# A change to a kernel

A Trainium2 kernel in raw Bass. Each change is traced through the code before it is run; then its result is given, and at the end why.

## The inputs

From the reference program:

~~~python
kernel_name = 'mk_macaron_d2_jaxref_r4_8c5c6d'
~~~

The reference program's inputs, by name, type and shape:

~~~text
L0_attn_x: float32 [8, 512, 256]
L0_attn_wq: float32 [256, 256]
L0_attn_wk: float32 [256, 256]
L0_attn_wv: float32 [256, 256]
L0_attn_in_proj_w: float32 [768, 256]
L0_attn_in_proj_b: float32 [768]
L0_attn_out_w: float32 [256, 256]
L0_attn_out_b: float32 [256]
L0_ffn_Wg: float32 [256, 8]
L0_ffn_W1: float32 [8, 256, 1024]
L0_ffn_b1: float32 [8, 1024]
L0_ffn_W2: float32 [8, 1024, 256]
L0_ffn_b2: float32 [8, 256]
L1_attn_w_q: float32 [16, 256, 64]
L1_attn_w_k: float32 [16, 256, 64]
L1_attn_w_v: float32 [16, 256, 64]
L1_attn_w_o: float32 [1024, 256]
L1_ffn_gate_w: float32 [16, 256]
L1_ffn_w1: float32 [16, 256, 128]
L1_ffn_w2: float32 [16, 128, 256]
L1_ffn_w3: float32 [16, 256, 128]
L1_ffn_ws1: float32 [256, 256]
L1_ffn_ws2: float32 [256, 256]
L1_ffn_ws3: float32 [256, 256]
~~~

## The kernel

This version passes the check below. Parts that the changes do not touch are left out, as marked.

~~~python
import concourse.bass as bass
from concourse import mybir
from contextlib import ExitStack
import numpy as np
F32 = mybir.dt.float32
F32R = mybir.dt.float32r
BF16 = mybir.dt.bfloat16
I32 = mybir.dt.int32
ALU = mybir.AluOpType
ACT = mybir.ActivationFunctionType
AX = mybir.AxisListType
ds = bass.ds
P = 128
TOK, D = 4096, 256
NT = TOK // P
KC = D // P
GT = 4
GTOK = GT * P
# ... lines 19 to 21 left out
E0, CAP, FF = 8, 1024, 1024
FC = FF // P
CC = CAP // P
SEG = P // E0
ROUNDS, WAYS, HOT = 14, 3, 8
ROW = D + E0
# ... lines 28 to 30 left out
        self.eng, self.sem, self.base, self.n = eng, sem, 0, 0
# ... lines 32 to 49 left out
        last = dve.bn_stats(stats[:, t], xs[:, t])
# ... lines 51 to 90 left out
    def sem(self, name):
        return self.nc.alloc_semaphore(name=f"{self.tag}_{name}")
def ffn0_route(nc, tag, x_in, x_out, rows, wg, const, idx):
    with ExitStack() as ctx:
        pool = Pools(nc, ctx, tag)
        sb, ps, sem = pool.sb, pool.ps, pool.sem
# ... lines 97 to 102 left out
        wg_sb = sb("wg", [P, KC, E0])
        logit = sb("logit", [P, E0, NT])
        gate = sb("gate", [P, NT, E0])
# ... lines 106 to 116 left out
        slot_i, col_i, row_i = (sb(n, [P, 2, E0, SEG], I32) for n in ("slot_i", "col_i", "row_i"))
        col_f = sb("col_f", [P, 2, E0, SEG])
        iota8 = sb("iota8", [P, CC])
        iota_b = sb("iota_b", [P, P], BF16)
        row_b = sb("row_b", [P, 2, E0, SEG], BF16)
        hot_c = sb("hot_c", [P, 2 * E0 * SEG, CC])
        ids = sb("ids", [P, 2 * E0 * SEG, 2 * CC], BF16)
# ... lines 124 to 126 left out
        minus_row = sb("minus_row", [P, 2, E0, SEG])
        id_sb = sb("id_sb", [P, E0, 2 * CC])
        tp = ps("tp", [P, 2, 2, 512])
        lg = ps("lg", [P, NT, E0])
        lt = ps("lt", [P, 512])
        sm = ps("sm", [P, 512])
        idp = ps("idp", [P, E0, 2 * CC])
# ... lines 134 to 147 left out
        before = const[:, C_TRI:C_TRI + P]
        CHUNKS = ((0, 2), (2, 5), (5, NG))
        block = ctx.enter_context(nc.Block())
        GROUPS = [(e, h, s0) for e in range(E0) for h in range(2) for s0 in range(0, SEG, HOT)]
# ... lines 152 to 179 left out
        def _(act):
            for g in range(NG):
# ... lines 182 to 184 left out
                for k in range(KC):
                    last = act.activation(xT[:, g % 2, k], tp[:, g % 2, k], ACT.Copy)
# ... lines 187 to 190 left out
            act.activation(gate[:], gate[:], ACT.Copy, scale=0.5).then_inc(gate_ready, 1)
            act.wait_ge(rows_ready, 1)
            for n, (e, h, s0) in enumerate(by_act):
# ... lines 194 to 202 left out
                act.activation(hot_a[:, n % 2], away[:], ACT.Relu, scale=-1.0, bias=const[:, C_POW:C_POW + 1]).then_inc(act_hot, 1)
        @block.tensor
        def _(pe):
# ... lines 206 to 234 left out
            pe.matmul(sm[:, 128:129], const[0:1, C_POW:C_POW + 1].to_broadcast([1, P]),
# ... lines 236 to 247 left out
            def place_ids(group, rows):
                e, h, s0 = group
                for n in range(HOT):
                    col = h * E0 * SEG + e * SEG + s0 + n
# ... lines 252 to 264 left out
        def _(dve):
# ... lines 266 to 313 left out
            st.link(dve.scalar_tensor_tensor(cand[:], ways, units[:, 0:1], lo[:].to_broadcast([P, WAYS]), ALU.mult, ALU.add))
            base = st.n
            with dve.Fori(0, ROUNDS) as i:
# ... lines 317 to 321 left out
                st.link(dve.tensor_scalar(got[:], sm[:, 0:WAYS], CAP - 0.5, None, ALU.is_ge, ALU.add, accum_out=many[:]))
                st.link(dve.scalar_tensor_tensor(lo[:], many[:], units[:, ds(i, 1)], lo[:], ALU.mult, ALU.add))
                st.link(dve.scalar_tensor_tensor(cand[:], ways, units[:, ds(i + 1, 1)], lo[:].to_broadcast([P, WAYS]),
                                                 ALU.mult, ALU.add))
            st.enter(ROUNDS * 3 + base)
            st.link(dve.tensor_scalar(high[:], lo[:], units[:, ROUNDS - 1:ROUNDS], None, ALU.add))
            st.mark(dve.tensor_scalar(over[:], lk[:], high[:], None, ALU.is_ge))
            st.mark(dve.tensor_scalar(ge[:], lk[:], lo[:], None, ALU.is_ge))
            st.wait()
            st.link(dve.tensor_tensor(tie[:], ge[:], over[:], ALU.subtract))
            st.mark(dve.tensor_tensor_scan(pre_over[:], over[:], over[:], 0.0, ALU.add, ALU.bypass))
            st.link(dve.tensor_tensor_scan(pre_tie[:], tie[:], tie[:], 0.0, ALU.add, ALU.bypass))
            dve.tensor_copy(tot2[:, 0:1], pre_over[:, 2 * P - 1:2 * P])
            dve.tensor_copy(tot2[:, 1:2], pre_tie[:, 2 * P - 1:2 * P]).then_inc(dve_for_pe, 1)
            dve.wait_ge(pe_done, 4)
            st.link(dve.tensor_copy(offs[:], sm[:, 0:4]))
            st.link(dve.tensor_tensor(off_tie[:], offs[:, 1:2], offs[:, 2:3], ALU.add))
            st.mark(dve.scalar_tensor_tensor(pre_over[:], pre_over[:], offs[:, 0:1], over[:], ALU.add, ALU.mult))
            st.link(dve.scalar_tensor_tensor(pre_tie[:], pre_tie[:], off_tie[:], tie[:], ALU.add, ALU.mult))
            dve.tensor_tensor(place[:], pre_over[:], pre_tie[:], ALU.add).then_inc(dve_for_pe, 1)
            dve.wait_ge(pe_done, 5)
            flat = lambda a: a[:].rearrange("p h e s -> p (h e s)")
            st.link(dve.tensor_scalar(flat(slot_i), lt[:, 0:2 * P], -1.0, None, ALU.add))
            st.mark(dve.tensor_scalar(flat(col_i), flat(slot_i), 7, None, ALU.arith_shift_right))
            st.link(dve.tensor_scalar(flat(row_i), flat(slot_i), 127, None, ALU.bitwise_and))
            st.mark(dve.tensor_copy(flat(col_f), flat(col_i)))
            dve.tensor_copy(flat(row_b), flat(row_i))
            dve.tensor_scalar(flat(minus_row), flat(row_i), -1.0, None, ALU.mult).then_inc(rows_ready, 1)
            st.mark(dve.tensor_copy(iota8[:], const[:, C_IOTA:C_IOTA + CC]))
            st.link(dve.tensor_copy(iota_b[:], const[:, C_IOTA:C_IOTA + P]))
            n_col = 2 * E0 * SEG
            st.link(dve.tensor_tensor(hot_c[:], flat(col_f).unsqueeze(2).to_broadcast([P, n_col, CC]),
                                      iota8[:].unsqueeze(1).to_broadcast([P, n_col, CC]), ALU.is_equal))
            st.mark(dve.tensor_scalar(ids[:, :, 0:CC], hot_c[:], const[:, C_PART:C_PART + 1], None, ALU.mult))
            for h in range(2):
                tiles = const[:, C_TILE:C_TILE + NT].rearrange("p (s h) -> p h s", h=2)[:, h]
                hv = lambda a: a.rearrange("p (h e s) c -> p h e s c", h=2, e=E0)[:, h]
                for e in range(E0):
                    last = dve.tensor_tensor(hv(ids[:, :, CC:2 * CC])[:, e], hv(hot_c[:])[:, e],
                                      tiles.unsqueeze(2).to_broadcast([P, SEG, CC]), ALU.mult)
            last.then_inc(dve_for_pe, 1)
            for n, group in enumerate(by_dve):
                if n >= 2:
                    dve.wait_ge(hot_used, n - 1)
                e, h, s0 = group
                each = row_b[:, h, e, s0:s0 + HOT].unsqueeze(2).to_broadcast([P, HOT, P])
                dve.tensor_tensor(hot_r[:, n % 2], iota_b[:].unsqueeze(1).to_broadcast([P, HOT, P]), each,
                                  ALU.is_equal).then_inc(hot_ready, 1)
            dve.wait_ge(hot_used, len(by_dve))
            dve.wait_ge(act_used, len(by_act))
            st.link(dve.tensor_copy(id_sb[:], idp[:]))
            dve.scalar_tensor_tensor(idx[:], id_sb[:, :, CC:2 * CC], float(P), id_sb[:, :, 0:CC],
                                     ALU.mult, ALU.add)
def ffn0_experts(nc, tag, rows, x_out, w1, b1, w2, b2, const, idx):
    with ExitStack() as ctx:
        pool = Pools(nc, ctx, tag)
        sb, ps, sem = pool.sb, pool.ps, pool.sem
        HALF = CAP // GTOK
        N = HALF * FC
        LAG, RING = 2, 4
        WCOL = KC * FF + FC * D
        PAIRS = CC // 2
        SPLIT_AT = (2, 3, 4, 5, 7, 9, 11, 13)
        TURN_AT = (8, 10, 12, 14)
        WS = len(SPLIT_AT)
        WP = WCOL // WS
        raw = sb("raw", [P, 2, WCOL])
        w_hi, w_lo = sb("w_hi", [P, 2, WCOL], F32R), sb("w_lo", [P, 2, WCOL], F32R)
        b1_sb = sb("b1", [P, 2, FC])
        b2_sb = sb("b2", [P, E0, D])
        xg = sb("xg", [P, CC, ROW])
        gates = sb("gates", [P, 2, CC])
        x_hi, x_lo = sb("x_hi", [P, 2, KC, CAP], F32R), sb("x_lo", [P, 2, KC, CAP], F32R)
        hid = sb("hid", [P, 2, GTOK])
        h_hi, h_lo = sb("h_hi", [P, RING, GTOK], F32R), sb("h_lo", [P, RING, GTOK], F32R)
        y = sb("y", [P, HALF, GT, D])
        h_ps = ps("h_ps", [P, 2, 512])
        t_ps = ps("t_ps", [P, 2, 512])
        o_ps = ps("o_ps", [P, HALF, GT, D])
        b1_in = [sem("b1_in0"), sem("b1_in1")]
# ... lines 402 to 407 stand in the diff
        w2_done, y_sum, y_ready, added = sem("w2_done"), sem("y_sum"), sem("y_ready"), [sem("added0"), sem("added1")]
        w1v = w1.rearrange("e (k p) f -> e p k f", p=P)
        w2v = w2.rearrange("e (f p) d -> e p f d", p=P)
        ident = const[:, C_ID:C_ID + P]
        block = ctx.enter_context(nc.Block())
        def w1_of(part, b, k, f):
            return part[:, b, k * FF + f * P:k * FF + (f + 1) * P]
        def w2_of(part, b, f):
            return part[:, b, KC * FF + f * D:KC * FF + (f + 1) * D]
        def loads_of(e, b):
            return 16 * (e // 2 + 1) if isinstance(e, int) else e * 8 + (8 if b else 16)
        def later(e):
            return not isinstance(e, int) or e > 0
        def over_experts(eng, body):
            body(0, 0, True)
            with eng.Fori(0, E0 // 2 - 1) as i:
                body(i * 2 + 1, 1, True)
                body(i * 2 + 2, 0, True)
            body(E0 - 1, 1, False)
        @block.sync
        def _(sp):
            def weights(e, b):
                sp.dma_start(raw[:, b, 0:KC * FF].rearrange("p (k f) -> p k f", k=KC), w1v[e]).then_inc(w_in[b], 16)
                sp.dma_start(raw[:, b, KC * FF:WCOL].rearrange("p (f d) -> p f d", f=FC), w2v[e]).then_inc(w_in[b], 16)
            def bias(e, b):
                sp.dma_start(b1_sb[:, b], b1[e]).then_inc(b1_in[b], 16)
            weights(0, 0)
            bias(0, 0)
            sp.dma_start(b2_sb[:], b2.rearrange("(o e) d -> o e d", o=1).to_broadcast([P, E0, D])).then_inc(b2_in, 16)
            weights(1, 1)
            bias(1, 1)
            for e in range(2, E0):
                sp.wait_ge(w_lo_done, (e - 1) * WS)
                weights(e, e % 2)
                if e > 2:
                    sp.wait_ge(hid_ready, (e - 2) * N)
                    bias(e - 1, (e - 1) % 2)
            sp.wait_ge(hid_ready, (E0 - 2) * N)
            bias(E0 - 1, (E0 - 1) % 2)
        @block.gpsimd
        def _(gp):
            def gather(e):
                for c in range(CC):
                    gp.indirect_dma_start(out=xg[:, c], out_offset=None, in_=rows,
                                          in_offset=bass.IndirectOffsetOnAxis(ap=idx[:, e, c:c + 1], axis=0)).then_inc(gathered[c // 2], 16)
            def gather_next(e):
                gp.wait_ge(t_ready, e * PAIRS)
# ... lines 455 to 466 stand in the diff
            gather_next(1)
            for e in range(E0):
                scatter(e, 0)
                if e + 2 < E0:
                    gather_next(e + 2)
                scatter(e, 1)
            for g in range(HALF):
                gp.wait_ge(added[g], E0 * 16 * GT)
        @block.tensor
        def _(pe):
            def transposes(e, j):
                pe.wait_ge(gathered[j], e * 32 + 32)
                if j >= 2 or later(e):
                    pe.wait_ge(x_lo_done, e * PAIRS + (j - 1))
                for c in range(2):
                    for k in range(KC):
                        last = pe.transpose(t_ps[:, j % 2, (k * 2 + c) * P:(k * 2 + c + 1) * P],
                                            xg[:, 2 * j + c, k * P:(k + 1) * P], ident)
                last.then_inc(t_ready, 1)
            def up(e, b, n):
                g, f = divmod(n, FC)
                if f == 0:
                    pe.wait_ge(x_lo_done, e * PAIRS + PAIRS // HALF * (g + 1))
                if n == 0:
                    pe.wait_ge(w_lo_done, e * WS + WS)
                if n >= 2 or later(e):
                    pe.wait_ge(hid_ready, e * N + (n - 1))
                for k in range(KC):
                    cols = slice(g * GTOK, (g + 1) * GTOK)
                    last = mm3(pe, h_ps[:, n % 2], w1_of(w_hi, b, k, f), w1_of(w_lo, b, k, f),
                               x_hi[:, b, k, cols], x_lo[:, b, k, cols], k == 0, k == KC - 1)
# ... lines 498 to 503 stand in the diff
                for t in range(GT):
# ... lines 505 to 511 stand in the diff
                    if n >= LAG:
                        down(e, b, n - LAG)
                    elif later(e):
                        down(e - 1, 1 - b, N + n - LAG)
                    if isinstance(e, int) and e == 0 and n in (0, 2):
                        transposes(0, 2 + n // 2)
                    if more and n in TURN_AT:
                        transposes(e + 1, TURN_AT.index(n))
            for j in range(PAIRS // HALF):
                transposes(0, j)
            over_experts(pe, body)
            for n in range(N - LAG, N):
                down(E0 - 1, 1, n)
        @block.scalar
        def _(act):
            def split_w(e, b, m):
                if m == 0:
                    act.wait_ge(w_in[b], 2 * loads_of(e, b))
                    if not isinstance(e, int) or e > 1:
                        act.wait_ge(w2_done, (e - 1) * N)
                cols = slice(m * WP, (m + 1) * WP)
                act.activation(w_hi[:, b, cols], raw[:, b, cols], ACT.Copy).then_inc(w_hi_done, 1)
            def split_x(e, b, j):
                act.wait_ge(t_ready, e * PAIRS + (j + 1))
                act.activation(x_hi[:, b, :, j * 2 * P:(j + 1) * 2 * P], t_ps[:, j % 2].rearrange("p (k c) -> p k c", k=KC),
                               ACT.Copy).then_inc(x_hi_done, 1)
            def scale_y(e, b, g):
                act.wait_ge(y_sum, e * HALF + (g + 1))
                for t in range(GT):
                    last = act.activation(y[:, g, t], y[:, g, t], ACT.Copy, scale=gates[:, b, g * GT + t:g * GT + t + 1])
                last.then_inc(y_ready, 1)
            def body(e, b, more):
                act.wait_ge(b1_in[b], loads_of(e, b))
                for n in range(N):
                    act.wait_ge(h_ready, e * N + (n + 1))
                    if n >= 2 or later(e):
                        act.wait_ge(hid_lo, e * N + (n - 1))
                    f = n % FC
                    act.activation(hid[:, n % 2], h_ps[:, n % 2], ACT.Gelu, bias=b1_sb[:, b, f:f + 1]).then_inc(hid_ready, 1)
                    act.wait_ge(hid_ready, e * N + (n + 1))
                    if n >= RING or later(e):
                        act.wait_ge(w2_done, e * N + (n + 1 - RING))
                    act.activation(h_hi[:, n % RING], hid[:, n % 2], ACT.Copy).then_inc(hid_hi, 1)
                    if more and n in SPLIT_AT:
                        split_w(e + 1, 1 - b, SPLIT_AT.index(n))
                    if isinstance(e, int) and e == 0 and n in (0, 2):
                        split_x(0, 0, 2 + n // 2)
                    if more and n in TURN_AT:
                        split_x(e + 1, 1 - b, TURN_AT.index(n))
                    if n == LAG and later(e):
                        scale_y(e - 1, 1 - b, 1)
                    if n == FC + LAG:
                        scale_y(e, b, 0)
            for m in range(WS):
                split_w(0, 0, m)
# ... lines 567 to 573 stand in the diff
                dve.wait_ge(w_hi_done, e * WS + (m + 1))
                cols = slice(m * WP, (m + 1) * WP)
                dve.tensor_tensor(w_lo[:, b, cols], raw[:, b, cols], w_hi[:, b, cols].bitcast(F32), ALU.subtract).then_inc(w_lo_done, 1)
            def split_x(e, b, j):
                dve.wait_ge(x_hi_done, e * PAIRS + (j + 1))
                cols = slice(j * 2 * P, (j + 1) * 2 * P)
                dve.tensor_tensor(x_lo[:, b, :, cols], t_ps[:, j % 2].rearrange("p (k c) -> p k c", k=KC),
                                  x_hi[:, b, :, cols].bitcast(F32), ALU.subtract).then_inc(x_lo_done, 1)
            def take_gates(e, b):
                for j in range(PAIRS):
                    dve.wait_ge(gathered[j], e * 32 + 32)
                if not isinstance(e, int) or e > 1:
                    dve.wait_ge(y_ready, (e - 1) * HALF)
                gate = xg[:, :, D + e] if isinstance(e, int) else xg[:, :, ds(e + D, 1)].rearrange("p c o -> p (c o)")
                dve.tensor_copy(gates[:, b], gate).then_inc(gates_done, 1)
            def b2_of(e):
                return b2_sb[:, e].unsqueeze(1) if isinstance(e, int) else b2_sb[:, ds(e, 1)]
            def add_b2(e, b, g):
                dve.wait_ge(w2_done, e * N + (g + 1) * FC)
                if later(e):
                    dve.wait_ge(added[g], e * (16 * GT))
                dve.tensor_tensor(y[:, g], o_ps[:, g], b2_of(e).to_broadcast([P, GT, D]), ALU.add).then_inc(y_sum, 1)
            def body(e, b, more):
                for n in range(N):
                    dve.wait_ge(hid_hi, e * N + (n + 1))
                    dve.tensor_tensor(h_lo[:, n % RING], hid[:, n % 2], h_hi[:, n % RING].bitcast(F32), ALU.subtract).then_inc(hid_lo, 1)
                    if more and n in SPLIT_AT:
                        split_w(e + 1, 1 - b, SPLIT_AT.index(n))
                    if isinstance(e, int) and e == 0 and n in (0, 2):
                        split_x(0, 0, 2 + n // 2)
                    if isinstance(e, int) and e == 0 and n == 3:
                        take_gates(0, 0)
                    if more and n in TURN_AT:
                        split_x(e + 1, 1 - b, TURN_AT.index(n))
                    if n == LAG and later(e):
                        add_b2(e - 1, 1 - b, 1)
                    if n == FC + LAG:
                        add_b2(e, b, 0)
                    if more and n == FC + 1:
                        take_gates(e + 1, 1 - b)
            for m in range(WS):
                split_w(0, 0, m)
            for j in range(PAIRS // HALF):
# ... lines 617 to 623 stand in the diff
HCOL = 2 * INTER
UCOL = KC * HCOL + D
COLS, BODY = 144, 8
TWO, TURN = 2, BODY // 2
TILE_STEPS = COLS // TWO
AHEAD = BODY
RAW, TAKE, BY_POOL = 4, 8, 12
CHUNKS = ((0, 2), (2, 5), (5, NG))
LOGIT = 2 * E1
CODE = 134 * P
def moe(nc, tag, x_in, x_out, xn_rows, o_rows, picks, here, gate_w, w1, w3, w2, const):
    with ExitStack() as ctx:
        pool = Pools(nc, ctx, tag, 512)
        sb, ps, sem = pool.sb, pool.ps, pool.sem
        big = sb("big", [P, 16 * NT * E1])
        w_hi, w_lo = sb("w_hi", [P, E1 * UCOL], F32R), sb("w_lo", [P, E1 * UCOL], F32R)
        raw, zw_hi, zw_lo = sb("raw", [P, RAW, UCOL]), sb("zw_hi", [P, SHARED * UCOL], F32R), sb("zw_lo", [P, SHARED * UCOL], F32R)
        xh, xl = sb("xh", [P, 2 * KC * GTOK], F32R), sb("xl", [P, 2 * KC * GTOK], F32R)
        xg = sb("xg", [P, BODY, D])
        s1, hid = sb("s1", [P, GTOK]), sb("hid", [P, GTOK])
        hh, hl = sb("hh", [P, SHARED * GTOK], F32R), sb("hl", [P, SHARED * GTOK], F32R)
        stats = sb("stats", [P, NT, 6])
        mean, var, rstd, shift, tmp = (sb(n, [P, NT]) for n in ("mean", "var", "rstd", "shift", "tmp"))
        half = sb("half", [P, NT], I32)
        gw, gw_hl = sb("gw", [P, KC, E1]), sb("gw_hl", [P, KC, P], F32R)
        best = sb("best", [P, NT, 8])
        r1, r2 = sb("r1", [P, NT]), sb("r2", [P, NT])
        g1, g2 = sb("g1", [P, NT, EG]), sb("g2", [P, NT, EG])
        less, ones, chosen = (sb(n, shape, BF16) for n, shape in (("less", [P, P]), ("ones", [P, P]), ("chosen", [P, NT * E1])))
        count_i, tiles_i = sb("count_i", [P, E1], I32), sb("tiles_i", [P, E1], I32)
        tiles, ends, starts, diagonal, own_end = (
            sb(n, [P, w]) for n, w in (("tiles", E1), ("ends", E1), ("starts", E1), ("diagonal", E1), ("own_end", 1)))
        iota_b = sb("iota_b", [P, COLS], BF16)
        tile_no = sb("tile_no", [P, AHEAD + COLS + BODY])
        passed = sb("passed", [P, AHEAD + COLS + BODY], BF16)
        ids, ids_i = sb("ids", [P, NT]), sb("ids_i", [P, NT], I32)
        place_i, row_i, col_i, back = (sb(n, [P, NT, TOPK], I32) for n in ("place_i", "row_i", "col_i", "back"))
        row, minus_row, col, coef = (sb(n, [P, NT, TOPK]) for n in ("row", "minus_row", "col", "coef"))
        slots, token_i = sb("slots", [P, COLS]), sb("token_i", [P, COLS], I32)
        owner = sb("owner", [P, AHEAD + COLS + BODY])
        N_WORDS = (AHEAD + COLS + BODY) // 8
        part_f, part_i = sb("part_f", [P, 2 * N_WORDS]), sb("part_i", [P, 2 * N_WORDS], I32)
        words = sb("words", [P, N_WORDS], I32)
        pa, ph, pt, po = (ps(n, [P, 2, 512]) for n in ("pa", "ph", "pt", "po"))
        loaded = [sem(f"loaded{g}") for g in range(NG)]
        c_loaded, own, norm_ready, xn_dve, xn_act, xn_stored = (
            sem(n) for n in ("c_loaded", "own", "norm_ready", "xn_dve", "xn_act", "xn_stored"))
        a_ready, a_hi_done, a_lo_done = sem("a_ready"), sem("a_hi_done"), sem("a_lo_done")
        gw_ready, lg_ready, lg_out, lg_back, soft_in, soft_out = (
            sem(n) for n in ("gw_ready", "lg_ready", "lg_out", "lg_back", "soft_in", "soft_out"))
        chosen_ready, ranked, passed_ready, owned, hot_ready, hot_used, ids_ready, token_ready, words_ready = (
            sem(n) for n in ("chosen_ready", "ranked", "passed_ready", "owned", "hot_ready", "hot_used", "ids_ready", "token_ready",
                             "words_ready"))
        w_in, w_hi_done, w_lo_pool, w_lo_dve = [sem(f"w_in{b}") for b in range(RAW)], sem("w_hi_done"), sem("w_lo_pool"), sem("w_lo_dve")
        gathered = [sem(f"gathered{s}") for s in range(TURN)]
        t_ready, x_hi_done, x_lo_done, h_ready, s1_ready, hid_ready = (
            sem(n) for n in ("t_ready", "x_hi_done", "x_lo_done", "h_ready", "s1_ready", "hid_ready"))
        ht_ready, h_hi_done, h_lo_done, o_ready, y_act, y_dve = (
            sem(n) for n in ("ht_ready", "h_hi_done", "h_lo_done", "o_ready", "y_act", "y_dve"))
        rows_ready, away_ready, hot_act = sem("rows_ready"), sem("away_ready"), sem("hot_act")
        factored, picks_out = sem("factored"), sem("picks_out")
        stored = [sem("stored0"), sem("stored1")]
        xs_in = [sem(f"xs_in{b}") for b in range(4)]
        xn_in = [sem("xn_in0"), sem("xn_in1")]
        z_ready, zx_hi, zx_lo, zh_ready, zs_ready, zhid_ready, zh_hi, zh_lo, zo_ready, po_free = (
            sem(f"z{n}") for n in ("t", "x_hi", "x_lo", "h", "s", "hid", "h_hi", "h_lo", "o", "po"))
        taken = [sem(f"taken{s}") for s in range(TAKE)]
        used, out_stored = sem("used"), [sem(f"out_stored{b}") for b in range(4)]
        xv = x_in.rearrange("(t p) d -> p t d", p=P)
        ov = x_out.rearrange("(t p) d -> p t d", p=P)
        nv = xn_rows.rearrange("(t p) d -> p t d", p=P)
        rv = o_rows.rearrange("(p c) d -> p c d", p=P)
        ident = const[:, C_ID:C_ID + P]
        xs = big[:].rearrange("p (t d) -> p t d", d=D)
        table = lambda n: big[:, n * NT * E1:(n + 1) * NT * E1].rearrange("p (t e) -> p t e", e=E1)
        lg, q2, pre, total, before, keep_t, keep = (table(n) for n in (0, 1, 2, 4, 5, 6, 7))
        sc, q, order, each = (table(n) for n in (8, 9, 10, 11))
        y = big[:, 0:BODY * D].rearrange("p (s d) -> p s d", d=D)
        takes = w_hi[:, 0:TAKE * TOPK * D].bitcast(F32).rearrange("p (s k d) -> p s k d", s=TAKE, d=D)
        xr = [part.rearrange("p (t d) -> p t d", d=D) for at in (12, 14, 0, 2) for part in (big[:, at * NT * E1:(at + 2) * NT * E1],)]
# ... lines 704 to 971 left out
        def _(act):
            def copy(out, in_, ready):
                act.activation(out, in_, ACT.Copy).then_inc(ready, 1)
# ... lines 975 to 979 left out
            def norm(g):
# ... lines 981 to 983 left out
                for t in range(g * GT + 2, g * GT + GT):
                    last = act.activation(xs[:, t], xs[:, t], ACT.Identity, scale=rstd[:, t:t + 1], bias=shift[:, t:t + 1])
# ... lines 986 to 991 left out
            def step(j, u, _):
# ... lines 993 to 1009 left out
                if within(j, 4) and u % 2 == 0:
# ... lines 1011 to 1014 left out
                    act.activation(y[:, TWO * s:TWO * s + TWO], po[:, s % 2].rearrange("p (m d) -> p m d", d=D),
                                   ACT.Copy).then_inc(y_act, 2)
# ... lines 1017 to 1035 left out
            def hot_rows():
                act.wait_ge(rows_ready, 1)
                for n in range(NT // 2):
# ... lines 1039 to 1047 left out
                    act.activation(hot_row[:, t % 3], away[:].rearrange("p (k c) -> p k c", k=TOPK), ACT.Relu, scale=-1.0,
# ... lines 1049 to 1086 left out
        def _(dve):
            st = Steps(dve, own)
            wide = lambda a: a[:].unsqueeze(2).to_broadcast([P, NT, E1])
# ... lines 1090 to 1121 left out
            def choose():
# ... lines 1123 to 1138 left out
                mine = g1[:].unsqueeze(3).to_broadcast([P, NT, EG, EG])
                other = g1[:].unsqueeze(2).to_broadcast([P, NT, EG, EG])
# ... lines 1141 to 1148 left out
                st.link(dve.tensor_tensor(by_group(q), by_group(sc), g1[:].unsqueeze(3).to_broadcast([P, NT, EG, E1 // EG]), ALU.mult))
# ... lines 1150 to 1152 left out
                fourth = best[:, :, TOPK - 1:TOPK].to_broadcast([P, NT, E1])
# ... lines 1154 to 1161 left out
            def places():
# ... lines 1163 to 1173 left out
                st.link(dve.scalar_tensor_tensor(by_expert(before), starts[:].unsqueeze(2).to_broadcast([P, E1, NT]), float(P),
# ... lines 1175 to 1188 left out
            def lists():
                for t in range(NT):
                    if t >= 3:
                        dve.wait_ge(hot_used, t - 2)
                    if t % 2 == 0:
                        dve.tensor_tensor(hot_row[:, t % 3], iota_b[:, 0:P].unsqueeze(1).to_broadcast([P, TOPK, P]),
                                          row[:, t].unsqueeze(2).to_broadcast([P, TOPK, P]), ALU.is_equal)
# ... lines 1196 to 1203 left out
            def owners():
# ... lines 1205 to 1208 left out
                st.link(dve.tensor_tensor(of_four, of_four, sixteenths.unsqueeze(1).to_broadcast([P, 2 * N_WORDS, 4]), ALU.mult))
# ... lines 1210 to 1343 left out
def attention0(nc, tag, x_in, x_out, wq, wk, wv, wqi, wki, wvi, b_in, b_row, wo, rope, mask, const):
    SCALE = DK0 ** -0.5
    with ExitStack() as ctx:
        pool = Pools(nc, ctx, tag)
        sb, ps, sem = pool.sb, pool.ps, pool.sem
        WC = KC * D
# ... lines 1350 to 1456 left out
        def _(sp):
# ... lines 1458 to 1468 left out
            sp.dma_start(rows_b[:], b_row.rearrange("(o n) d -> o n d", o=1).to_broadcast([P, 2, D])).then_inc(b_vec_in, 16)
# ... lines 1470 to 1650 left out
        def _(act):
            def copy(out, in_, done, **more):
                act.activation(out, in_, ACT.Copy, **more).then_inc(done, 1)
# ... lines 1654 to 1729 left out
            copy(w_hi[:, 3], raw[:, 3], wh_done, scale=SCALE)
# ... lines 1731 to 1745 left out
        def _(gp):
# ... lines 1747 to 1759 left out
            def batch(b, buf, first, last_one):
# ... lines 1761 to 1765 left out
                gp.tensor_tensor(x_res[:], x_res[:], rows_b[:, 1].unsqueeze(1).to_broadcast([P, GT, D]), ALU.add).then_inc(xb_ready, 1)
# ... lines 1767 to 1773 left out
        def _(dve):
# ... lines 1775 to 1829 left out
            def maxima_out(quad, par, b, before):
# ... lines 1831 to 1834 left out
                each = nm[:, par].unsqueeze(2).to_broadcast([P, QT, 2, 4])
                st.link(dve.tensor_copy(out[:, :, :, 0:4], each))
                dve.tensor_tensor(out[:, :, :, 4:8], each, out[:, :, :, 0:4].bitcast(F32), ALU.subtract).then_inc(nm_ready, 1)
            def do(job, b, buf):
# ... lines 1839 to 1855 left out
                elif kind == "v2":
# ... lines 1857 to 1859 left out
                    row = rows_b[:, 0].rearrange("p (o h i) -> p o h i", o=1, i=DK0).to_broadcast([P, 2, H0, DK0])
# ... lines 1861 to 1863 left out
                elif kind == "zt":
# ... lines 1865 to 1871 left out
                    dve.tensor_tensor(z[:, :, c:c + 4 * DK0].rearrange("p t (g i) -> p t g i", g=4), each[:, :, :, 0:DK0],
                                      inv[:, m % 2].unsqueeze(3).to_broadcast([P, QT, 4, DK0]), ALU.mult).then_inc(m_done[bank(job, b)], 1)
# ... lines 1874 to 1961 left out
def attention1(nc, tag, x_in, x_out, o_rows, picks, wq, wk, wv, wo, const):
    SCALE = DK1 ** -0.5
    with ExitStack() as ctx:
        pool = Pools(nc, ctx, tag, 256)
        sb, ps, sem = pool.sb, pool.ps, pool.sem
        WC = H1 * DK1
        HALF = WC // 2
# ... lines 1969 to 1977 left out
        v = sb("v", [P, 2, QT, HALF])
# ... lines 1979 to 1989 left out
        picks_in, added, taken = sem("picks_in"), sem("added"), [[sem(f"taken{b}{n}") for n in range(2)] for b in range(2)]
# ... lines 1991 to 2056 left out
        def _(pe):
# ... lines 2058 to 2076 left out
            def project_v(hf, t, place, b):
                take(place, b)
                for k in range(KC):
                    c = k * WC + hf * HALF
                    last = mm3(pe, m_ps, x_hi[:, k, t * P:(t + 1) * P], x_lo[:, k, t * P:(t + 1) * P],
                               w_hi[2][:, c:c + HALF], w_lo[2][:, c:c + HALF], k == 0, k == KC - 1)
# ... lines 2083 to 2192 left out
        def _(act):
            def copy(out, in_, done, scale=1.0):
                act.activation(out, in_, ACT.Copy, scale=scale).then_inc(done, 1)
# ... lines 2196 to 2280 left out
        def _(gp):
            one = const[:, C_POW:C_POW + 1].unsqueeze(2).unsqueeze(3).to_broadcast([P, QT, 2, DK1])
            def widen(pair, buf):
                gp.wait_ge(inv_ready, pair + 1)
                each = inv[:, buf].rearrange("p (h t) -> p t h", h=2).unsqueeze(3).to_broadcast([P, QT, 2, DK1])
                gp.tensor_tensor(wide[:, buf], each, one, ALU.mult).then_inc(wide_ready, 1)
            def fetch(k, b, first):
# ... lines 2288 to 2291 left out
                for t in range(GT):
                    if k >= 2 and t % 2 == 0:
                        gp.wait_ge(added, b * 2 * TOPK + ((k - 2) * 2 + t // 2 + 1))
# ... lines 2295 to 2319 left out
        def _(dve):
# ... lines 2321 to 2330 left out
            def add_rows(k, half_n, b):
# ... lines 2332 to 2334 left out
                if k:
                    dve.wait_ge(added, b * 2 * TOPK + ((k - 1) * 2 + half_n + 1))
# ... lines 2337 to 2340 left out
                last.then_inc(added, 1)
# ... lines 2342 to 2367 left out
            def next_norm(pr, s, b):
# ... lines 2369 to 2371 left out
                if (pr, s) == (4, 2):
                    dve.wait_ge(added, b * 2 * TOPK + 2 * TOPK)
# ... lines 2374 to 2479 left out
def program(nc, x, wg, w1, b1, w2, b2, wq, wk, wv, wqi, wki, wvi, b_in, b_row, wo, rope, mask,
# ... lines 2481 to 2486 left out
    with ExitStack() as ctx:
# ... lines 2488 to 2494 left out
        def ffn0(tag, x_in, x_out):
            with ExitStack() as held:
                idx = held.enter_context(nc.sbuf_tensor(f"{tag}_idx", [P, E0, CC], I32))
# ... lines 2498 to 2535 left out
def kernel(L0_attn_x, L0_attn_wq, L0_attn_wk, L0_attn_wv, L0_attn_in_proj_w, L0_attn_in_proj_b, L0_attn_out_w,
# ... lines 2537 to 2545 left out
    both = lambda w, s: np.concatenate([a(w), a(s).reshape(D, 2, P).transpose(1, 0, 2)])
    arrays = {
# ... lines 2548 to 2550 left out
        "b1": a(L0_ffn_b1).reshape(E0, FC, P).transpose(0, 2, 1),
# ... lines 2552 to 2576 left out
    taken = {name: nc.dram_tensor(f"{name}_dram", array.shape, F32, kind="ExternalInput").ap() for name, array in arrays.items()}
# ... lines 2578 to 2581 left out
~~~

## The check

Each version is built for the chip and then run in the instruction-level simulator with its race detector on. The run must end, and the outputs must be finite and agree with the reference within bounds. A version can fail by a data race, a semaphore race, a deadlock, NaN or inf, wrong values, a read of memory that it has not written, or a refusal by the build. The simulator fills memory that was never written with NaN and refuses most reads of bytes that still belong to an earlier tile.

## Change 1, to the kernel above

~~~diff
--- before.py
+++ after.py
@@ -402,6 +402,7 @@
         w_in = [sem("w_in0"), sem("w_in1")]
         w_hi_done, w_lo_done = sem("w_hi_done"), sem("w_lo_done")
         b2_in = sem("b2_in")
+        end_done, end_sum, end_ready = sem("end_done"), sem("end_sum"), sem("end_ready")
         gathered, gates_done = [sem(f"gathered{j}") for j in range(PAIRS)], sem("gates_done")
         t_ready, x_hi_done, x_lo_done = sem("t_ready"), sem("x_hi_done"), sem("x_lo_done")
         h_ready, hid_ready, hid_hi, hid_lo = sem("h_ready"), sem("hid_ready"), sem("hid_hi"), sem("hid_lo")
@@ -455,12 +456,16 @@
                 gp.wait_ge(gates_done, e)
                 gather(e)
             def scatter(e, g):
-                gp.wait_ge(y_ready, e * HALF + g + 1)
+                in_end = (e, g) == (E0 - 1, HALF - 1)
+                if not in_end:
+                    gp.wait_ge(y_ready, e * HALF + g + 1)
                 if g == 0 and e > 0:
                     for half_ in range(HALF):
                         gp.wait_ge(added[half_], e * 16 * GT)
                 for t in range(GT):
                     c = g * GT + t
+                    if in_end:
+                        gp.wait_ge(end_ready, t + 1)
                     gp.indirect_dma_start(out=x_out, out_offset=bass.IndirectOffsetOnAxis(ap=idx[:, e, c:c + 1], axis=0),
                                           in_=y[:, g, t], in_offset=None, compute_op=ALU.add).then_inc(added[g], 16)
             gather(0)
@@ -498,6 +503,7 @@
                 last.then_inc(h_ready, 1)
             def down(e, b, n):
                 g, f = divmod(n, FC)
+                in_end = isinstance(e, int) and e == E0 - 1 and n == N - 1
                 pe.wait_ge(hid_lo, e * N + (n + 1))
                 if f == 0 and later(e):
                     pe.wait_ge(y_sum, (e - 1) * HALF + (g + 1))
@@ -505,7 +511,9 @@
                     cols = slice(t * P, (t + 1) * P)
                     last = mm3(pe, o_ps[:, g, t], h_hi[:, n % RING, cols], h_lo[:, n % RING, cols],
                                w2_of(w_hi, b, f), w2_of(w_lo, b, f), f == 0 and t % 2 == 0, f == FC - 1)
-                last.then_inc(w2_done, 1)
+                    if in_end and t < GT - 1:
+                        last.then_inc(end_done, 1)
+                last.then_inc(end_done if in_end else w2_done, 1)
             def body(e, b, more):
                 for n in range(N):
                     up(e, b, n)
@@ -567,7 +575,9 @@
             for j in range(PAIRS // HALF):
                 split_x(0, 0, j)
             over_experts(act, body)
-            scale_y(E0 - 1, 1, 1)
+            for t in range(GT):
+                act.wait_ge(end_sum, t + 1)
+                act.activation(y[:, 1, t], y[:, 1, t], ACT.Copy, scale=gates[:, 1, GT + t:GT + t + 1]).then_inc(end_ready, 1)
         @block.vector
         def _(dve):
             def split_w(e, b, m):
@@ -617,7 +627,10 @@
                 split_x(0, 0, j)
             dve.wait_ge(b2_in, 16)
             over_experts(dve, body)
-            add_b2(E0 - 1, 1, 1)
+            dve.wait_ge(added[1], (E0 - 1) * (16 * GT))
+            for t in range(0, GT, 2):
+                dve.wait_ge(end_done, t + 2)
+                dve.tensor_tensor(y[:, 1, t:t + 2], o_ps[:, 1, t:t + 2], b2_of(E0 - 1).to_broadcast([P, 2, D]), ALU.add).then_inc(end_sum, 2)
 E1, TOPK, EG, TOPG = 16, 4, 4, 2
 SHARED = 2
 INTER = 128
~~~

### Trace

1. The diff, hunk by hunk.
- Hunk 1 allocates semaphores `end_done`, `end_sum`, `end_ready`.
- Hunk 2, GpSimd `scatter`: for (e, g) = (7, 1) the wait on `y_ready` is replaced by `end_ready >= t + 1` before each scatter of `y[:, 1, t]`.
- Hunks 3 and 4, PE `down`: for e = 7, n = 15 each tile t increments `end_done`, and `w2_done` is not incremented; the tiles are `o_ps[:, 1, t]`.
- Hunk 5, ScalarE: `scale_y(7, 1, 1)` becomes four activations, each behind `end_sum >= t + 1`, each incrementing `end_ready`.
- Hunk 6, VectorE: `add_b2(7, 1, 1)` becomes a wait on `added[1]` and two adds of two tiles, behind `end_done >= t + 2`, incrementing `end_sum` by 2.

2. Constants. GT = 4, GTOK = 512, HALF = 2, FC = 8, N = 16, LAG = 2, RING = 4, PAIRS = 4, E0 = 8. The loop `Fori(0, 3)` covers experts 1 to 6; experts 0 and 7 are Python ints.

3. When is `in_end` true in `down`? `body(7, 1, False)` calls `down(6, 0, 14)` and `down(6, 0, 15)` at n = 0, 1, and there e == 6. It then calls `down(7, 1, 0..13)`. The tail `for n in range(N - LAG, N)` calls `down(7, 1, 14)` and `down(7, 1, 15)`. Only the last call qualifies. Inside the loop `isinstance(e, int)` is false and short-circuits the comparison.

4. Count of `end_done`. At t = 0, 1, 2 `if in_end and t < GT - 1` adds 1 each; after the loop the `last` of t = 3 adds the fourth. Each matmul carries one increment. The body of `mm3` is left out; its returned `last` already serves as the completion signal for `w2_done` and `h_ready`. The Trainium skill, "TensorE: Matmul & The Clock Gate", states that matmuls start and end in program order, so value v means tiles 0 to v − 1 are complete. VectorE waits for 2 and 4; both are reached.

5. Does anyone still need `w2_done` = 128? It now stops at 127. The waiters:
- `split_w`: `(e - 1) * N`, largest for e = 7, 96.
- ScalarE body: `e * N + (n + 1 - RING)`, largest 112 + 12 = 124.
- `add_b2`: (6, g = 1) gives 112, (7, g = 0) gives 120; the call that needed 128 is the removed one.
No printed wait exceeds 124.

6. PSUM banks. `h_ps` and `t_ps` are 4096 bytes per partition each, two whole banks. `o_ps` is 2 × 4 × 256 × 4 = 8192 bytes, four banks; the sum is 16384 bytes, all of PSUM, so every tensor starts on a bank edge. A tile is 1024 bytes, so for g = 1 tiles 0, 1 fill one bank and tiles 2, 3 the next. This agrees with the start flag `f == 0 and t % 2 == 0`, one per bank.
Does VectorE read a bank that PE still writes? The Trainium skill, "PSUM — Partial Sum Buffer", warns that two engines in one bank collide even at disjoint columns. Trip t = 0 waits `end_done >= 2` and reads `o_ps[:, 1, 0:2]`, a whole bank whose two tiles are complete at f = 7, with f = 0 to 6 earlier in PE order. PE is then writing tiles 2, 3 in the other bank. Trip t = 2 waits for 4, after the final matmul. PE issues nothing later in this block, and ScalarE touches only SBUF in its tail. The pairing by two tiles closes the suspicion.

7. Overwrite of `y[:, 1]`. Its earlier readers are the four DMAs of `scatter(6, 1)`. `dve.wait_ge(added[1], (E0 - 1) * (16 * GT))` is 448 = 7 experts × 4 × 16, the value the removed `add_b2` used. Can expert 7's scatters help fill 448? They wait on `end_ready`, which follows `end_sum`, which follows this wait, so only experts 0 to 6 contribute. The earlier ScalarE write, `scale_y(6, 0, 1)`, precedes those scatters through `y_ready >= 14`.

8. Operands of the new add. `y[:, 1, t:t + 2]` and `o_ps[:, 1, t:t + 2]` are [P, 2, D]; `b2_of(7)` is [P, 1, D], broadcast to [P, 2, D]. One input is in PSUM, one in SBUF, the output in SBUF, all fp32. `b2_sb` is covered by `dve.wait_ge(b2_in, 16)`. The two adds write disjoint tiles and neither reads the other's output. The preceding VectorE instruction writes `h_lo` slot 3, which the adds do not touch. An increment of 2 from a compute instruction has a precedent in `.then_inc(y_act, 2)`; the producer is a single engine with a strict FIFO queue, so `end_sum` goes 0, 2, 4.

9. ScalarE tail. Waits 1 and 2 are first met by the first add, which wrote tiles 0, 1; waits 3 and 4 by the second, which wrote tiles 2, 3. Only one increment can first meet each wait. The activation on tile 0 or 1 may overlap the second add, on different bytes. The scale columns are `GT + t` = 4 to 7 of `gates[:, 1]`, as in `scale_y` with b = 1, g = 1. Who wrote them? `take_gates(7, 1)` at n = 9 of expert 6 on VectorE, which increments `gates_done`; many later VectorE instructions and their waits lie before the add that raises `end_sum`, and `scale_y(7, 1, 0)` already reads the same copy behind `y_sum >= 15`. No later `take_gates` exists, since `more` is false.

10. Removed increments. `y_sum` now ends at 15: PE waits at most `(7 - 1) * 2 + 2` = 14, `scale_y(7, 1, 0)` waits 15. `y_ready` ends at 15: `take_gates(7)` waits 12, `scatter(7, 0)` waits 15, and the wait for 16 is skipped by `if not in_end`. All remain reachable.

11. Scatters of (7, 1). Scatter t waits `end_ready >= t + 1`, raised by the activation on `y[:, 1, t]` from one FIFO engine, and reads only that tile with index column c = 4 + t. The DRAM accumulates into `x_out`: `scatter(7, 0)` waits both `added` at 448 before any expert 7 DMA is issued, and that is earlier in the same GpSimd stream. Within expert 7 the eight DMAs use distinct slots of `idx[:, 7]`; no wait on `added[0]` stood between the halves before, and `idx` is unchanged. The closing wait `E0 * 16 * GT` = 512 is reached by 32 DMAs per half.

12. Cycles and resources. The tail chain runs `hid_lo` 128, `end_done`, `end_sum`, `end_ready`, `added[1]`; VectorE raises `hid_lo` 128 in its body before its tail waits. `scatter(6, 1)` needs `y_ready` 14 from n = 2 of expert 7. No cycle forms. Three semaphores are added, no SBUF or PSUM. How `alloc_semaphore` releases or clears across blocks is left out, so a total cannot be formed; the new ones follow the same `sem` helper.

13. Weighing. No fault is found in the printed lines: counts, reachability and values match the removed code. The riskiest new access is the read of `o_ps[:, 1, 0:2]` while PE still writes tiles 2, 3; `dve.wait_ge(end_done, t + 2)` with the two-tile slice keeps it in a finished, separate bank. The version is expected to pass.

Verdict before the run: it passes the check (chance of passing: 90 in 100).

### Result

The version passed the check. It also gave the right result on a Trainium2 chip.

## Why change 1 passed

A near version failed with a data race:

~~~text
PsumBankConflict: PSUM bank conflict (core 0): DVE READ(ae_o_ps) and the earlier PE WRITE(ae_o_ps) both use PSUM bank 6, partitions 0-31, and nothing orders them: the earlier instruction is PE instruction #2832 and engine DVE is only synchronized with PE instructions through #2829.
Prior Instruction I-3097 :  PE Matmult out=[dt.float32@ae_o_ps_set+1280:[[2048, 128], [1, 256]]] in=[dt.float32r@ae_w_hi_set+7936:[[8192, 128], [1, 256]], dt.float32r@ae_h_lo_set+1664:[[2048, 128], [1, 128]]] start_tensor_calc=False stop_tensor_calc=True tile_size=(128, 128) tile_position=(0, 0)  update:S[ae_end_done]++1
[cut]
~~~

From that version to this one:

~~~diff
--- before.py
+++ after.py
@@ -629,7 +629,7 @@
             over_experts(dve, body)
             dve.wait_ge(added[1], (E0 - 1) * (16 * GT))
-            for t in range(GT):
-                dve.wait_ge(end_done, t + 1)
-                dve.tensor_tensor(y[:, 1, t], o_ps[:, 1, t], b2_sb[:, E0 - 1], ALU.add).then_inc(end_sum, 1)
+            for t in range(0, GT, 2):
+                dve.wait_ge(end_done, t + 2)
+                dve.tensor_tensor(y[:, 1, t:t + 2], o_ps[:, 1, t:t + 2], b2_of(E0 - 1).to_broadcast([P, 2, D]), ALU.add).then_inc(end_sum, 2)
 E1, TOPK, EG, TOPG = 16, 4, 4, 2
 SHARED = 2
~~~

The exposed place is VectorE's tail read of `o_ps[:, 1]` while PE still runs the last `down`. A tile of `o_ps` is 256 fp32, 1024 bytes, so tiles 0 and 1 share one 2 KiB bank and tiles 2 and 3 the next. The Trainium skill, "PSUM — Partial Sum Buffer", gives the rule: two engines in one bank and quadrant collide even on disjoint columns, so a wait must cover the bank. `dve.wait_ge(end_done, t + 2)` with the slice `t:t + 2` does that: 2 releases a finished bank, and 4 follows the last matmul.

The near version waited `end_done >= t + 1` and read one tile. Its message names a DVE read and a PE write of `ae_o_ps` in bank 6. The write's offset 1280 = (1 × 4 + 1) × 256 is `o_ps[:, 1, 1]`, and it carries `S[ae_end_done]++1`. VectorE was synchronized through #2829, three PE instructions short of #2832, and the message is cut before naming the read. By the diff it is the read of tile 0 at t = 0: the read of tile 1 waits for `end_done` 2, which that write raises, and tiles 2 and 3 lie in the next bank. By that page such an overlap raises `PSUM_COLLISION` on the chip; no chip run of the near version is shown. Before the change, `add_b2` waited for `w2_done` 128, after all four tiles.

The trace in hindsight. Step 6 decided it: its bank sum of 16384 bytes, with `o_ps` placed after `h_ps` and `t_ps` in the order declared, puts tiles 0 and 1 of `o_ps[:, 1]` in bank 6, the bank the near message names. 

Step 4 rested on the left-out body of `mm3`; the near message shows `S[ae_end_done]++1` attached to a matmul. Step 11 rested on distinct rows in `idx[:, 7]`, whose construction is partly left out. Step 12 left the semaphore total and the clearing across blocks open; the build, the clean run and the right result on the chip settle both for this kernel.

To carry over. When one wait for a whole group of matmuls is split into per-tile signals so that PSUM is read earlier, compute the bytes per tile and check that each wait covers every matmul still writing the 2 KiB bank being read, not only the tile.
